# A change to a kernel

A Trainium2 kernel in raw Bass. Each change is traced through the code before it is run; then its result is given, and at the end why.

## The inputs

From the reference program:

~~~python
kernel_name = 'mk_conv_preact_d2_conv_nchw64_c0c82d'
~~~

The reference program's inputs, by name, type and shape:

~~~text
x: float32 [4, 64, 512, 512]
L0_conv_w: float32 [1, 1, 3]
L1_conv_dl1_w1: float32 [16, 16]
L1_conv_dl1_b1: float32 [16]
L1_conv_dl1_w2: float32 [144, 16]
L1_conv_dl1_b2: float32 [144]
L1_conv_dl2_w1: float32 [16, 16]
L1_conv_dl2_b1: float32 [16]
L1_conv_dl2_w2: float32 [400, 16]
L1_conv_dl2_b2: float32 [400]
L1_conv_fs_hid_w: float32 [144, 48]
L1_conv_fs_hid_b: float32 [144]
L1_conv_fs_dw_w: float32 [144, 3, 3]
L1_conv_fs_dw_b: float32 [144]
L1_conv_fs_ln_w: float32 [48]
L1_conv_fs_ln_b: float32 [48]
L1_conv_fs_out_w: float32 [48, 48]
L1_conv_fs_out_b: float32 [48]
L1_conv_last_w: float32 [64, 64]
L1_conv_last_b: float32 [64]
~~~

## The kernel

This version passes the check below. Parts that the changes do not touch are left out, as marked.

~~~python
from contextlib import ExitStack
import numpy as np
import concourse.bass as bass
from concourse import mybir
F32 = mybir.dt.float32
F16 = mybir.dt.float16
ALU = mybir.AluOpType
ACT = mybir.ActivationFunctionType
AX = mybir.AxisListType.X
C = 64
NL = 16
NF = C - NL
PS = 8
WIN = PS + 2
NWIN = WIN * WIN
PX = PS * PS
NSPEC = 128
NG = 2 * NSPEC + PX
HID_SCALE = 64.0
SPEC_SCALE = 8.0
LO = 64
SETK = 9 + 25 + 2
# ... lines 23 to 25 left out
QKB = 8
VB = 16
def spectral_rows():
    rows = []
# ... lines 30 to 41 left out
def dft_tables():
    rows = spectral_rows()
    y, x = np.meshgrid(np.arange(PS), np.arange(PS), indexing="ij")
    E = np.zeros((10, NG, NWIN + 1))
    inverse = np.zeros((NSPEC, PX))
# ... lines 47 to 91 left out
def bands(H):
    out = []
    n = -(-H // LB_ROWS)
    for i in range(n):
        r0, r1 = i * H // n, (i + 1) * H // n
# ... lines 97 to 100 left out
def program(nc, t):
    x, out, scratch = t["x"], t["out"], t["local_scratch"]
    B, _, H, W = x.shape
    HW = H * W
    HH = H // 2
    NPR = H // PS
    PW = W // PS
    NPAIR = PW // 2
    SR = 8
    NST = HH // SR
    NCH = NPAIR // 8
    NS1 = PW // 4
    NQK, NV = NF // QKB, NF // VB
    HWID = W // 2
    NRG = PS * HWID // 512
    RPG = PS // NRG
    BANDS = bands(H)
    NB = len(BANDS)
    assert W == 512 and NPAIR % 8 == 0 and NST % 2 == 0 and NS1 == 16 and NRG == 4
    ctx = ExitStack()
    with ctx:
        def sb(name, shape, dt=F32):
            return ctx.enter_context(nc.sbuf_tensor(name, shape, dt))
        def sem(name):
            return ctx.enter_context(nc.semaphore(name))
        banks = ctx.enter_context(nc.psum_tensor("banks", [128, 8, 512], F32))
        K = {n: sb(n, list(t[n].shape)) for n in ("center", "chan_avg", "identity", "inverse")}
# ... lines 128 to 134 left out
        ln_w = sb("ln_w", [2 * NF, 1])
# ... lines 136 to 140 left out
        final_w = sb("final_w", [128, 2, C])
        G = [sb(f"G_{part}", [NWIN + 1, NF, NG], F16) for part in ("hi", "lo")]
# ... lines 143 to 147 left out
        eps_ln = sb("eps_ln", [128, 1])
        s_const = sem("constants_loaded")
        s_set = sem("constants_set")
        sp_passed = sem("sync_passed_its_waits")
        early = ctx.enter_context(ExitStack())
        K["diagonals"] = early.enter_context(nc.sbuf_tensor("diagonals", [128, 138], F32))
        local_k = early.enter_context(nc.sbuf_tensor("local_k", [128, B * NL + 1, SETK], F32))
        with ExitStack() as st:
            for n in ("pair_avg", "quad_avg", "from_prev", "from_next", "pick_half0", "pick_half1",
                      "pick_freq", "pick_out", "side0", "side1", "ones_row", "w_scale", "bias_scale", "spread"):
                K[n] = st.enter_context(nc.sbuf_tensor(n, list(t[n].shape), F32))
            def sb1(name, shape):
                return st.enter_context(nc.sbuf_tensor(name, shape, F32))
            def sem1(name):
                return st.enter_context(nc.semaphore(name))
# ... lines 163 to 179 left out
            KB = sb1("KB", [NL, B, SETK])
# ... lines 181 to 201 left out
            with nc.Block() as block:
                @block.sync
                def _(sp):
# ... lines 205 to 234 left out
                    with sp.Fori(0, B) as b:
                        with sp.Fori(0, NST // 2) as n2:
                            for par in range(2):
                                sp.wait_ge(stat_done, b * NST + n2 * 2 + par + 1)
                                sp.sem_inc(sp_passed, 1)
# ... lines 240 to 242 left out
                def _(pool):
                    nc.gpsimd.memset(final_w[:, :, :], 0.0).then_inc(s_set, 1)
                    nc.gpsimd.memset(eps_gn[:, :], EPS_GN).then_inc(s_set, 1)
                    nc.gpsimd.memset(eps_ln[:, :], EPS_LN).then_inc(s_set, 1)
# ... lines 247 to 251 left out
                def _(pe):
                    pe.wait_ge(s_const, NCONST[0])
                    for n in range(NG // 32):
# ... lines 255 to 257 left out
                        kind = min(n * 32 // NSPEC, 2)
                        for j in range(32):
                            last = nc.tensor.matmul(banks[0:NWIN + 1, j // 8, (j % 8) * NF:(j % 8 + 1) * NF],
                                                    ebuf[:, j * (NWIN + 1):(j + 1) * (NWIN + 1)],
                                                    dw_wb[:, kind * NF:(kind + 1) * NF], start=True, stop=True)
                        last.then_inc(table_mm, 1)
                    last = nc.tensor.matmul(banks[0:2 * NF, 6, 0:C], out_w2[:, :, :].rearrange("m s c -> m (s c)"),
                                            last_wT[:, 0, :], start=True, stop=True)
                    last = nc.tensor.matmul(banks[:, 6, 100:101], last_wT[:, :, :].rearrange("m s c -> m (s c)"),
                                            out_b[:, :], start=True, stop=True)
                    last.then_inc(prep_pe, 1)
# ... lines 269 to 302 left out
                    for q in range(9):
                        last = nc.tensor.matmul(banks[0:NL, 6, 16 + q * B:16 + (q + 1) * B], w2T[0][:, q, :],
                                                hid[0][:, :], start=True, stop=True)
                    last.then_inc(prep_pe, 1)
# ... lines 307 to 310 left out
                    for q in range(25):
                        last = nc.tensor.matmul(banks[0:NL, 7, 16 + q * B:16 + (q + 1) * B], w2T[1][:, q, :],
                                                hid[1][:, :], start=True, stop=True)
                    last.then_inc(prep_pe, 1)
                    pe.wait_ge(prep_dve, 12)
                    for c in range(NL):
                        last = nc.tensor.matmul(banks[:, c // 3 % 6, c % 3 * B * SETK:(c % 3 + 1) * B * SETK],
                                                K["spread"][:, c * 128:(c + 1) * 128],
                                                KB[:, :, :].rearrange("p b q -> p (b q)"), start=True, stop=True)
                    last.then_inc(prep_pe, 1)
                @block.scalar
                def _(act):
# ... lines 323 to 332 left out
                    nc.scalar.activation(V["g"][:, :], V["t2"][:, :], ACT.Sigmoid).then_inc(prep_act, 1)
                    act.wait_ge(prep_dve, 8)
                    nc.scalar.activation(V["r2"][:, :], V["i2"][:, :], ACT.Sqrt).then_inc(prep_act, 1)
# ... lines 336 to 342 left out
                def _(dve):
                    v = nc.vector
                    dve.sem_inc(stat_done, 2)
                    steps = [0]
                    def link(ins):
                        steps[0] += 1
                        ins.then_inc(prep_chain, 1)
                        dve.wait_ge(prep_chain, steps[0])
# ... lines 351 to 366 left out
                    with dve.Fori(0, B) as b:
                        with dve.Fori(0, NST // 2) as n2:
                            for par in range(2):
                                n = n2 * 2 + par
                                dve.wait_ge(x_in[par], 16 * (b * (NST // 2) + n2) + 16)
# ... lines 372 to 376 left out
                    for b in range(B):
                        last = v.bn_aggr(mv[:, b, :], stats[:, b, :, :].rearrange("p n s -> p (n s)"))
# ... lines 379 to 399 left out
                    link(v.tensor_scalar(V["t1"][:, :], banks[:, 4, 32:32 + B], gate_w[:, 0:1], None, ALU.mult))
                    link(v.scalar_tensor_tensor(V["t1"][:, :], V["s"][:, :], gate_w[:, 1:2], V["t1"][:, :],
                                                ALU.mult, ALU.add))
                    link(v.scalar_tensor_tensor(V["t1"][:, :], banks[:, 4, 40:40 + B], gate_w[:, 2:3], V["t1"][:, :],
                                                ALU.mult, ALU.add))
                    done(v.tensor_scalar(V["t2"][:, :], V["t1"][:, :], 1.0 / HW, None, ALU.mult), 5)
# ... lines 406 to 446 left out
                    link(v.tensor_scalar(B49[:, :], AB[:, 1, :], K["ones_row"][:, :], None, ALU.add))
                    for b in range(B):
                        last = v.tensor_scalar(Bb[:, b, :], ones49[:, :], B49[:, b:b + 1], None, ALU.mult)
                    done(last, 10)
                    link(v.tensor_tensor(CS[:, :, :], H0[:, 3:5, :], H1[:, 3:5, :], ALU.add))
                    link(v.tensor_scalar(TOT[:, :], H0[:, 5, :], float(HW), None, ALU.mult))
                    for q in range(9):
# ... lines 454 to 457 left out
                        if dy:
                            link(v.tensor_tensor(dst, dst, side[:, 0, :], ALU.subtract))
                        if dx:
                            link(v.tensor_tensor(dst, dst, CS[:, 0 if dx > 0 else 1, :], ALU.subtract))
# ... lines 462 to 464 left out
                    v.tensor_scalar(in_a[:, :], AB[:, 0, :], K["ones_row"][:, :], None, ALU.add)
                    dve.wait_ge(prep_pe, 8)
                    for b in range(B):
                        link(v.tensor_scalar(bias_row[:, b, :], banks[0:NF + 1, b % 4, 0:3 * NF],
                                             K["bias_scale"][:, :], None, ALU.mult))
                        link(v.scalar_tensor_tensor(bias_row[:, b, :], hid_wb[:, :], K["w_scale"][:, :],
                                                    bias_row[:, b, :], ALU.mult, ALU.add))
                        v.tensor_copy(hid_m[0][LO:LO + NF + 1, b, :], bias_row[:, b, :])
                        link(v.tensor_copy(hid_m[0][0:NF + 1, b, :], bias_row[:, b, :]))
                        link(v.tensor_tensor(hid_m[1][0:NF + 1, b, :], bias_row[:, b, :], hid_m[0][0:NF + 1, b, :],
                                             ALU.subtract))
# ... lines 476 to 478 left out
                    link(v.tensor_tensor(PR[:, :, :], KB[:, :, 0:9], ST[:, :, :], ALU.mult))
                    link(v.tensor_reduce(pooled2[:, :], PR[:, :, :], AX, ALU.add))
                    done(v.tensor_scalar(pooled2s[:, :], pooled2[:, :], 1.0 / HW, None, ALU.mult), 11)
                    dve.wait_ge(prep_pe, 11)
                    for b in range(B):
                        v.tensor_tensor(KB[:, b, 9:34], banks[0:NL, 7, 16 + b:16 + 25 * B:B], b2[1][:, :], ALU.add)
                        v.tensor_copy(KB[:, b, 34:35], H0[:, 6, b:b + 1])
                        last = v.tensor_copy(KB[:, b, 35:36], H0[:, 7, b:b + 1])
                    done(last, 12)
# ... lines 488 to 491 left out
        with ExitStack() as st:
            def sb3(name, shape):
                return st.enter_context(nc.sbuf_tensor(name, shape, F32))
            def sem3(name):
                return st.enter_context(nc.semaphore(name))
# ... lines 497 to 515 left out
            with nc.Block() as block:
                def cells():
                    return [(n, n // NB, n % NB) for n in range(NSTEP)]
                def store_local(sp, k, n, b, c2):
                    ch, bd = n // NB, n % NB
                    r0, r1 = BANDS[bd][0]
                    sp.wait_ge(l_y2, k * NSTEP + n + 3)
                    sp.sem_inc(sp_passed, 1)
                    sp.dma_start(scratch[b, c2 * 2 + ch, r0:r1, :], y2[0:r1 - r0, n % 2, :]
                                 ).then_inc(l_st[n % 2], 16)
                @block.sync
                def _(sp):
                    sp.sem_inc(l_st[0], 1)
                    sp.sem_inc(l_st[1], 1)
                    with sp.Fori(0, B) as b:
                        with sp.Fori(0, NL // 2) as c2:
                            k = b * (NL // 2) + c2
                            for n, ch, bd in cells():
                                z0, z1 = BANDS[bd][2]
                                sp.wait_ge(l_z, k * NSTEP + n + 1)
                                sp.sem_inc(sp_passed, 1)
                                sp.dma_start(xl[0:z1 - z0, n % 2, :], x[b, c2 * 2 + ch, z0:z1, :]
                                             ).then_inc(l_in[n % 2], 16)
                                if n >= LAG:
                                    store_local(sp, k, n - LAG, b, c2)
                            for n in range(NSTEP - LAG, NSTEP):
                                store_local(sp, k, n, b, c2)
                    for n in (0, 1):
                        sp.wait_ge(l_st[n], 1 + 16 * (B * NL // 2) * NB)
                def y1_out(act, k, n):
# ... lines 546 to 548 left out
                    nc.scalar.copy(y1[0:a1 - a0, n % 2, 2:W + 2], banks[0:a1 - a0, n % 2, :]).then_inc(l_y1, 1)
                @block.scalar
                def _(act):
                    act.sem_inc(l_z, 2)
                    act.sem_inc(l_y1, 2)
                    act.wait_ge(l_set, 2)
                    with act.Fori(0, B) as b:
                        with act.Fori(0, NL // 2) as c2:
                            k = b * (NL // 2) + c2
                            for n, ch, bd in cells():
# ... lines 559 to 562 left out
                                nc.scalar.activation(zl[0:z1 - z0, n % 2, 1:W + 1], xl[0:z1 - z0, n % 2, :],
                                                     ACT.Identity, bias=taps[0:z1 - z0, ch, 35:36],
                                                     scale=taps[0:z1 - z0, ch, 34:35]).then_inc(l_z, 1)
# ... lines 566 to 568 left out
                @block.tensor
                def _(pe):
                    pe.sem_inc(l_p1, 2)
                    pe.sem_inc(l_p2, 2)
                    pe.wait_ge(l_set, 2)
                    def three(k, n):
                        ch, bd = n // NB, n % NB
                        (r0, r1), (a0, a1), (z0, z1) = BANDS[bd]
# ... lines 577 to 579 left out
                        for dx in range(3):
                            last = nc.tensor.matmul(banks[0:a1 - a0, n % 2, :],
                                                    T3[0:z1 - z0, ch, dx, off:off + a1 - a0],
                                                    zl[0:z1 - z0, n % 2, dx:dx + W], start=dx == 0, stop=dx == 2)
                        last.then_inc(l_p1, 1)
                    def five(k, n):
                        ch, bd = n // NB, n % NB
                        (r0, r1), (a0, a1), (z0, z1) = BANDS[bd]
                        pe.wait_ge(l_y1, k * NSTEP + n + 3)
                        pe.wait_ge(l_y2, k * NSTEP + n + 1)
                        off = r0 - a0
                        for dx in range(5):
                            last = nc.tensor.matmul(banks[0:r1 - r0, 2 + n % 2, :],
                                                    T5[0:a1 - a0, ch, dx, off:off + r1 - r0],
                                                    y1[0:a1 - a0, n % 2, dx:dx + W], start=dx == 0, stop=dx == 4)
                        last.then_inc(l_p2, 1)
                    with pe.Fori(0, B) as b:
                        with pe.Fori(0, NL // 2) as c2:
                            k = b * (NL // 2) + c2
# ... lines 599 to 605 left out
                @block.vector
                def _(dve):
                    v = nc.vector
                    for n in (0, 1):
                        v.memset(zl[:, n, :], 0.0)
                        last = v.memset(y1[:, n, :], 0.0)
                    last.then_inc(l_set, 2)
                    dve.sem_inc(l_y2, 2)
                    dve.sem_inc(l_chain, 1)
                    def matrices(cell, ch):
# ... lines 616 to 620 left out
                        for T, side, first in ((T3, 3, 0), (T5, 5, 9)):
                            for ky in range(side):
                                if ky:
                                    dve.wait_ge(l_chain, base + n)
                                for dx in range(side):
                                    s = 3 + ky - side // 2
                                    tap = taps[:, ch, first + ky * side + dx:first + ky * side + dx + 1]
                                    diagonal = K["diagonals"][:, s:s + 132]
                                    if ky == 0:
                                        i = v.tensor_scalar(T[:, ch, dx, :], diagonal, tap, None, ALU.mult)
                                    else:
                                        i = v.scalar_tensor_tensor(T[:, ch, dx, :], diagonal, tap, T[:, ch, dx, :],
                                                                   ALU.mult, ALU.add)
# ... lines 634 to 637 left out
                    def y2_out(k, n):
                        r0, r1 = BANDS[n % NB][0]
                        dve.wait_ge(l_p2, k * NSTEP + n + 3)
                        dve.wait_ge(l_st[n % 2], 16 * (k * NB + n // 2) + 1)
                        v.tensor_copy(y2[0:r1 - r0, n % 2, :], banks[0:r1 - r0, 2 + n % 2, :]).then_inc(l_y2, 1)
                    for _part in matrices(0, 0):
                        pass
                    with dve.Fori(0, B * NL // 2) as k:
                        for ch in range(2):
                            parts = matrices(2 * k + ch + 1, 1 - ch)
                            for n in range(ch * NB, (ch + 1) * NB):
                                next(parts, None)
                                if n == (ch + 1) * NB - 1:
                                    for _part in parts:
                                        pass
                                y2_out(k, n)
        early.close()
        band = sb("band", [NF + 1, WIN, W + 2])
        wins = sb("wins", [128, (W + 2) * WIN + 128 - NWIN], F16)
        hidden = [sb(f"hidden_{part}", [NWIN + 1, 3 * NF, PW], F16) for part in ("hi", "lo")]
# ... lines 658 to 666 stand in the diff
        ot = sb("ot", [128, PS, HWID])
        hid_cur = [sb(f"hid_cur_{part}", [128, 3 * NF], F16) for part in ("hi", "lo")]
        in_a_cur = sb("in_a_cur", [NF + 1, 1])
        a_cur = sb("a_cur", [128, 1])
# ... lines 671 to 676 stand in the diff
        wins_hi = sem("windows_high_parts")
        wins_lo = sem("windows_low_parts")
        s1_mm = sem("s1_products")
        s1_act = sem("hidden_high_parts")
        s1_dve = sem("hidden_low_parts")
        qk_mm = sem("qk_products")
        qk_act = sem("k_spectra_copied")
        qk_dve = sem("spectral_products")
        v_mm = sem("v_products")
        v_act = sem("v_copied")
        o_mm = sem("inverse_dft")
        o_act = sem("inverse_dft_copied")
        oc_mm = sem("centered")
        sq_act = sem("squared")
        var_mm = sem("variance")
        ln_act = sem("variance_log")
        r_act = sem("rstd_ready")
        vt_mm = sem("v_transposed")
        t_dve = sem("normed_ready")
        y_dve = sem("mixed_ready")
        fin_mm = sem("final_products")
        fin_dve = sem("final_sums")
        xr_in = sem("residual_x_in")
        y2_in = sem("local_branch_in")
# ... lines 701 to 718 stand in the diff
                nc.gpsimd.memset(band[:, :, :], 1.0).then_inc(m_set, 1)
# ... lines 720 to 727 stand in the diff
                pool.sem_inc(xa_done, 1)
                with pool.Fori(0, B) as b:
                    pool.wait_ge(cur_set, b + 1)
                    pool.sem_inc(pool_passed, 1)
                    with pool.Fori(0, NPR) as j:
                        k = b * NPR + j
                        after(pool, xr_in, 32 * (k + 1))
                        pool.sem_inc(pool_passed, 1)
                        nc.gpsimd.tensor_scalar(xa[:, :, :], xa[:, :, :], a_cur[:, :], c_cur[:, :],
                                                ALU.mult, ALU.add).then_inc(xa_done, 1)
            @block.sync
            def _(sp):
                for s in (xr_in, y2_in, stored):
                    sp.sem_inc(s, 1)
                sp.sem_inc(band_in, 1)
                sp.wait_ge(m_set, 8)
                def load_band(b, k, j, y0, n, at):
                    sp.dma_start(band[0:NF, at:at + n, 1:W + 1], x[b, NL:C, bass.ds(y0, n), :]
                                 ).then_inc(band_in, 16)
# ... lines 747 to 751 left out
                def load_rest(b, k, j):
                    after(sp, fin_dve, 4 * k)
                    sp.sem_inc(sp_passed, 1)
                    after(sp, fin_mm, 4 * k)
                    sp.sem_inc(sp_passed, 1)
                    for s in range(2):
                        sp.dma_start(xa[C * s:C * (s + 1), :, :],
                                     x[b, :, bass.ds(j * PS, PS), HWID * s:HWID * (s + 1)]).then_inc(xr_in, 16)
                        p = 2 * NF + NL * s
                        sp.dma_start(mixed[p:p + NL, :, :],
                                     scratch[b, :, bass.ds(j * PS, PS), HWID * s:HWID * (s + 1)]).then_inc(y2_in, 16)
                def store(b, k, j):
                    after(sp, fin_dve, 4 * (k + 1))
                    sp.sem_inc(sp_passed, 1)
                    for s in range(2):
                        sp.dma_start(out[b, :, bass.ds(j * PS, PS), HWID * s:HWID * (s + 1)],
                                     ot[C * s:C * (s + 1), :, :]).then_inc(stored, 16)
                def band_free(k):
                    after(sp, wins_lo, 4 * k)
                    sp.sem_inc(sp_passed, 1)
                with sp.Fori(0, B) as b:
                    k0 = b * NPR
                    band_free(k0)
                    set_row(0, "zeros")
                    set_row(WIN - 1, "ones")
                    sp.wait_ge(edge_rows_in, 64 * b + 32)
                    load_band(b, k0, 0, 0, PS + 1, 1)
                    band_free(k0 + 1)
                    set_row(0, "ones")
                    sp.wait_ge(edge_rows_in, 64 * b + 48)
                    load_band(b, k0 + 1, 1, PS - 1, WIN, 0)
# ... lines 783 to 799 stand in the diff
                sp.wait_ge(stored, 32 * B * NPR + 1)
            @block.tensor
            def _(pe):
                for s in (s1_mm, qk_mm, v_mm, o_mm, oc_mm, var_mm, vt_mm, fin_mm):
# ... lines 804 to 818 stand in the diff
                def split_product(to, ch, columns, o):
                    for n, (g, h) in enumerate(((0, 1), (0, 0), (1, 0))):
                        last = nc.tensor.matmul(to, G[g][:, ch, columns], hidden[h][:, o, :], start=n == 0, stop=n == 2)
                    return last
                def s2_qk(k, q):
                    if q == 0:
                        after(pe, s1_dve, 16 * k + 16)
                    elif q >= 2:
                        after(pe, qk_dve, 6 * k + q - 1)
                    for part in range(2):
                        for c in range(QKB):
                            ch = q * QKB + c
                            last = split_product(banks[:, q % 2 * 2 + part, c * PW:(c + 1) * PW], ch,
                                                 slice(part * NSPEC, (part + 1) * NSPEC), part * NF + ch)
                    last.then_inc(qk_mm, 1)
                def s2_v(k, r):
# ... lines 835 to 841 stand in the diff
                                             slice(2 * NSPEC, NG), 2 * NF + ch)
# ... lines 843 to 876 stand in the diff
                        after(pe, y2_in, 32 * (k + 1))
# ... lines 878 to 958 stand in the diff
                    for i in range(4):
                        window_hi(b * NPR, i)
                    rows_of_batch(act, b, row)
            @block.vector
            def _(dve):
                v = nc.vector
                for s in (wins_lo, s1_dve, qk_dve, t_dve, y_dve, fin_dve):
                    dve.sem_inc(s, 1)
                def window_lo(k, i):
                    after(dve, wins_hi, 4 * k + i + 1)
                    lo, hi = window_part(i)
                    v.scalar_tensor_tensor(window_at(LO, lo, hi), band[:, :, lo:hi].rearrange("p y x -> p x y"),
                                           in_a_cur[:, :], window_at(0, lo, hi), ALU.mult, ALU.subtract
# ... lines 972 to 978 stand in the diff
                    v.scalar_tensor_tensor(mixed[0:2 * NF, :, 64 * c:64 * (c + 1)],
                                           normed[:, :].rearrange("p (y x) -> p y x", y=PS), ln_b[:, :],
                                           banks[0:2 * NF, BVT, :].rearrange("p (y x) -> p y x", y=PS),
                                           ALU.add, ALU.mult).then_inc(y_dve, 1)
                def final(k, f):
                    if f == 0:
                        after(dve, xa_done, k + 1)
# ... lines 986 to 1013 stand in the diff
                        v.tensor_copy(hid_cur[part][:, :], hid_m[part][:, bass.ds(b, 1), :].rearrange("p b o -> p (b o)"))
                    v.tensor_copy(in_a_cur[:, :], in_a[:, bass.ds(b, 1)])
                    v.tensor_copy(a_cur[:, :], res_a[:, bass.ds(b, 1)])
                    v.tensor_copy(c_cur[:, :], res_c[:, bass.ds(b, 1)]).then_inc(cur_set, 1)
                    for i in range(4):
                        window_lo(b * NPR, i)
                    rows_of_batch(dve, b, row)
def kernel(**inputs):
    import numpy as _np
    import concourse.bacc as _bacc
    from concourse import mybir as _mybir
    from concourse.bass_utils import run_bass_kernel_spmd as _run
    def a(name):
        return _np.asarray(inputs[name])
    def twice(v):
        return _np.concatenate([v, v]).reshape(-1, 1)
    table, inverse = dft_tables()
    arrays = dict(shape_constants())
    arrays["inverse"] = inverse
    arrays["dft"] = table.reshape(NG // 32, 10, 32 * (NWIN + 1))
    B, _, H, W = a("x").shape
# ... lines 1035 to 1038 left out
    for n, side in ((1, 3), (2, 5)):
        pre = f"L1_conv_dl{n}_"
        arrays[f"mlp{n}_w1T"] = a(pre + "w1").T
        arrays[f"mlp{n}_b1"] = a(pre + "b1").reshape(NL, 1)
        arrays[f"mlp{n}_w2T"] = a(pre + "w2").reshape(NL, side * side, NL).transpose(2, 1, 0)
# ... lines 1044 to 1046 left out
    arrays["ln_w"] = twice(a("L1_conv_fs_ln_w"))
# ... lines 1048 to 1055 left out
    t = {n: nc.dram_tensor(f"in_{n}_dram", v.shape, f32, kind="ExternalInput").ap() for n, v in arrays.items()}
    t["out"] = nc.dram_tensor("out_0_dram", (B, C, H, W), f32, kind="ExternalOutput").ap()
    t["local_scratch"] = nc.dram_tensor("local_scratch", (B, NL, H, W), f32, kind="Internal").ap()
# ... lines 1059 to 1061 left out
~~~

## The check

Each version is built for the chip and then run in the instruction-level simulator with its race detector on. The run must end, and the outputs must be finite and agree with the reference within bounds. A version can fail by a data race, a semaphore race, a deadlock, NaN or inf, wrong values, a read of memory that it has not written, or a refusal by the build. The simulator fills memory that was never written with NaN and refuses most reads of bytes that still belong to an earlier tile. The race detector takes semaphore waits and drains, with what follows from them, as order. Queue order serves between TensorE's matmuls and transposes, except in the row-tile case below; on another engine it does not order a compute instruction's write after an earlier compute instruction's read, whatever the distance. It also counts as data races, when nothing orders them, two engines on one PSUM bank and 32-partition quadrant, reads included; two matmuls from different row tiles of one tiling mode into one bank and quadrant; and two Pool instructions in which different Q7 cores both read or both write the same 16 partitions, the cores being counted from each operand's start partition. A wait on an engine's compute instruction covers its earlier compute instructions. Most reads of SBUF or PSUM bytes last written under another tensor's name are refused, padding included.

## Change 1, to the kernel above

~~~diff
--- before.py
+++ after.py
@@ -658,9 +658,9 @@
         prod = sb("prod", [NSPEC, NPAIR, 2, NF])
         vpix = sb("vpix", [PX, NPAIR, 2, NF])
         kspec = sb("kspec", [NSPEC, 2, QKB * PW])
-        osb = sb("osb", [128, 512])
-        sq = sb("sq", [128, 512])
-        rstd = sb("rstd", [2 * NF, 512])
+        osb = sb("osb", [128, NCH, 512])
+        sq = sb("sq", [128, 2, 512])
+        rstd = sb("rstd", [2 * NF, 2, 512])
         normed = sb("normed", [2 * NF, 512])
         mixed = sb("mixed", [128, PS, HWID])
         xa = sb("xa", [128, PS, HWID])
@@ -671,6 +671,7 @@
         c_cur = sb("c_cur", [128, 1])
         m_set = sem("main_tiles_set")
         band_in = sem("band_in")
+        pe_passed = sem("pe_passed_its_waits")
         pool_passed = sem("pool_passed_its_waits")
         edge_rows_in = sem("edge_rows_of_band_in")
         cur_set = sem("batch_coefficients_set")
@@ -701,18 +702,47 @@
         xa_done = sem("residual_scaled")
         stored = sem("output_stored")
         BO, BOC, BVAR, BVT = 4, 5, 6, 7
+        BCEN = (BOC, BO)
+        BFIN = (BVAR, BVT)
         def after(eng, s, count):
             eng.wait_ge(s, count + 1)
+        BLOCKS = [f"s{m}" for m in range(NS1)] + [f"q{q}" for q in range(NQK)] + [f"v{r}" for r in range(NV)]
+        PLAN = {"s1": ["o0"], "s2": ["f0"], "s4": ["o1"], "s5": ["f1"], "s7": ["o2"], "s8": ["f2"],
+                "s10": ["o3"], "s11": ["f3"], "s13": ["c0"], "s15": ["c1", "r0", "t0"],
+                "q1": ["r1"], "q2": ["c2", "t1"], "q3": ["r2", "c3"], "q4": ["r3", "t2"], "q5": ["t3"]}
+        PLAN_ACT = {"s1": ["o0"], "s4": ["o1"], "s7": ["o2"], "s10": ["o3"], "s13": ["c0"], "s15": ["c1", "r0"],
+                    "q1": ["r1", "w0"], "q2": ["c2", "w1"], "q3": ["r2", "c3"], "q4": ["r3"],
+                    "q5": ["w2"], "v0": ["w3"]}
+        PLAN_DVE = {"s2": ["f0"], "s5": ["f1"], "s8": ["f2"], "s11": ["f3"],
+                    "q0": ["n0"], "q1": ["n1"], "q2": ["w0"], "q3": ["w1", "n2"], "q4": ["n3"], "q5": ["w2"],
+                    "v0": ["w3"]}
         def rows_of_batch(eng, b, row):
             k0 = b * NPR
-            row(k0, None, True)
-            with eng.Fori(1, NPR - 1) as j:
-                row(k0 + j, k0 + j - 1, True)
-            row(k0 + (NPR - 1), k0 + (NPR - 2), False)
-            row(None, k0 + (NPR - 1), False)
+            row(k0, None, None, True)
+            row(k0 + 1, k0, None, True)
+            with eng.Fori(2, NPR - 1) as j:
+                row(k0 + j, k0 + j - 1, k0 + j - 2, True)
+            row(k0 + (NPR - 1), k0 + (NPR - 2), k0 + (NPR - 3), False)
+            row(None, k0 + (NPR - 1), k0 + (NPR - 2), False)
+            row(None, None, k0 + (NPR - 1), False)
+        def run_row(plan, main, steps, k, kl, kf, following):
+            for block in BLOCKS:
+                if k is not None:
+                    main[block[0]](k, int(block[1:]))
+                for step in plan.get(block, ()):
+                    kind, n = step[0], int(step[1:])
+                    if kind == "f":
+                        if kf is not None:
+                            steps[kind](kf, n)
+                    elif kind == "w":
+                        if following:
+                            steps[kind](k + 1, n)
+                    elif kl is not None:
+                        steps[kind](kl, n)
         def window_part(i):
             return i * (W // 4), (i + 1) * (W // 4) + (2 if i == 3 else 0)
-        PART_BEHIND = {4: 0, 8: 1, 12: 2, 15: 3}
+        def s1_slot(m):
+            return (m + 1) % 2 * 2
         with nc.Block() as block:
             @block.gpsimd
             def _(pool):
@@ -720,8 +750,8 @@
                 nc.gpsimd.memset(hidden[0][:, :, :], 1.0).then_inc(m_set, 1)
                 nc.gpsimd.memset(hidden[1][:, :, :], 0.0).then_inc(m_set, 1)
                 nc.gpsimd.memset(wins[:, :], 0.0).then_inc(m_set, 1)
-                nc.gpsimd.memset(osb[:, :], 0.0).then_inc(m_set, 1)
-                nc.gpsimd.memset(sq[:, :], 0.0).then_inc(m_set, 1)
+                nc.gpsimd.memset(osb[:, :, :], 0.0).then_inc(m_set, 1)
+                nc.gpsimd.memset(sq[:, :, :], 0.0).then_inc(m_set, 1)
                 pool.wait_ge(m_set, 6)
                 nc.gpsimd.memset(band[:, :, 0:1], 0.0).then_inc(m_set, 1)
                 nc.gpsimd.memset(band[:, :, W + 1:W + 2], 0.0).then_inc(m_set, 1)
@@ -783,17 +813,19 @@
                     band_free(k0 + 2)
                     load_band(b, k0 + 2, 2, 2 * PS - 1, WIN, 0)
                     load_rest(b, k0, 0)
-                    with sp.Fori(3, NPR - 1) as j:
+                    band_free(k0 + 3)
+                    load_band(b, k0 + 3, 3, 3 * PS - 1, WIN, 0)
+                    with sp.Fori(4, NPR - 1) as j:
                         band_free(k0 + j)
                         load_band(b, k0 + j, j, j * PS - 1, WIN, 0)
-                        store(b, k0 + j - 3, j - 3)
-                        load_rest(b, k0 + j - 2, j - 2)
+                        store(b, k0 + j - 4, j - 4)
+                        load_rest(b, k0 + j - 3, j - 3)
                     j = NPR - 1
                     band_free(k0 + j)
                     set_row(WIN - 1, "zeros")
                     sp.wait_ge(edge_rows_in, 64 * b + 64)
                     load_band(b, k0 + j, j, j * PS - 1, WIN - 1, 0)
-                    for j in range(NPR - 3, NPR):
+                    for j in range(NPR - 4, NPR):
                         store(b, k0 + j - 1, j - 1)
                         load_rest(b, k0 + j, j)
                     store(b, k0 + NPR - 1, NPR - 1)
@@ -804,15 +836,17 @@
                     pe.sem_inc(s, 1)
                 pe.wait_ge(m_set, 8)
                 def s1(k, m):
-                    if m == 0:
-                        after(pe, v_act, 3 * k)
+                    if m == 1:
+                        pe.wait_ge(v_act, 3 * k + 2)
                     elif m >= 2:
                         after(pe, s1_dve, 16 * k + m - 1)
                     after(pe, wins_lo, 4 * k + min(m // 4 + 1 + (m % 4 == 3), 4))
+                    if m == 0:
+                        pe.wait_ge(v_act, 3 * k - 1 + 2)
                     for i in range(4):
                         x0 = (4 * m + i) * PS
                         for part in range(2):
-                            last = nc.tensor.matmul(banks[:, m % 2 * 2 + i // 2, i % 2 * 3 * NF:(i % 2 + 1) * 3 * NF],
+                            last = nc.tensor.matmul(banks[:, s1_slot(m) + i // 2, i % 2 * 3 * NF:(i % 2 + 1) * 3 * NF],
                                                     wins[:, x0 * WIN:x0 * WIN + 128], hid_cur[part][:, :],
                                                     start=part == 0, stop=part == 1)
                     last.then_inc(s1_mm, 1)
@@ -835,7 +869,7 @@
                     if r < 2:
                         after(pe, qk_dve, 6 * k + 5 + r)
                     else:
-                        after(pe, v_act, 3 * k + 1)
+                        pe.wait_ge(v_act, 3 * k + 1 + 2)
                     for c in range(VB):
                         ch = r * VB + c
                         last = split_product(banks[0:PX, r % 2 * 2 + c // 8, c % 8 * PW:(c % 8 + 1) * PW], ch,
@@ -843,34 +877,35 @@
                     last.then_inc(v_mm, 1)
                 def chunk_out(bank, i):
                     return banks[0:2 * NF, bank, :].rearrange("p (y i x) -> p y i x", y=PS, i=8)[:, :, i, :]
-                def norm_step(k, m):
-                    c, step = m // 4, m % 4
-                    if step == 0:
-                        if c == 0:
-                            after(pe, fin_dve, 4 * k)
-                        after(pe, o_act, 4 * k + c)
-                        for i in range(8):
-                            last = nc.tensor.matmul(chunk_out(BO, i),
-                                                    prod[:, 8 * c + i, :, :].rearrange("p s c -> p (s c)"),
-                                                    K["inverse"][:, :].rearrange("p (y x) -> p y x", y=PS),
-                                                    start=True, stop=True)
-                        last.then_inc(o_mm, 1)
-                    elif step == 1:
-                        after(pe, o_act, 4 * k + c + 1)
-                        after(pe, t_dve, 4 * k + c)
-                        nc.tensor.matmul(banks[:, BOC, :], K["center"][:, :], osb[:, :],
-                                         start=True, stop=True).then_inc(oc_mm, 1)
-                    elif step == 2:
-                        after(pe, sq_act, 4 * k + c + 1)
-                        after(pe, ln_act, 4 * k + c)
-                        after(pe, y_dve, 4 * k + c)
-                        nc.tensor.matmul(banks[:, BVAR, :], K["chan_avg"][:, :], sq[:, :],
-                                         start=True, stop=True).then_inc(var_mm, 1)
-                        for i in range(8):
-                            last = nc.tensor.transpose(chunk_out(BVT, i),
-                                                       vpix[:, 8 * c + i, :, :].rearrange("p s c -> p (s c)"),
-                                                       K["identity"][:, :].rearrange("p (y x) -> p y x", y=PS))
-                        last.then_inc(vt_mm, 1)
+                def inverse_dft(k, c):
+                    after(pe, t_dve, 4 * k)
+                    after(pe, o_act, 4 * k + c)
+                    for i in range(8):
+                        last = nc.tensor.matmul(chunk_out(BO, i),
+                                                prod[:, 8 * c + i, :, :].rearrange("p s c -> p (s c)"),
+                                                K["inverse"][:, :].rearrange("p (y x) -> p y x", y=PS),
+                                                start=True, stop=True)
+                    last.then_inc(o_mm, 1)
+                def center(k, c):
+                    after(pe, o_act, 4 * k + (c + 1 if c == 0 else NCH))
+                    after(pe, t_dve, 4 * k + max(c - 1, 0))
+                    nc.tensor.matmul(banks[:, BCEN[c % 2], :], K["center"][:, :], osb[:, c, :],
+                                     start=True, stop=True).then_inc(oc_mm, 1)
+                def variance(k, c):
+                    if c == 0:
+                        after(pe, fin_dve, 4 * k)
+                    after(pe, ln_act, 4 * k + c)
+                    after(pe, sq_act, 4 * k + c + 1)
+                    nc.tensor.matmul(banks[:, BVAR, :], K["chan_avg"][:, :], sq[:, c % 2, :],
+                                     start=True, stop=True).then_inc(var_mm, 1)
+                def transpose_v(k, c):
+                    after(pe, y_dve, 4 * k + c)
+                    pe.sem_inc(pe_passed, 1)
+                    for i in range(8):
+                        last = nc.tensor.transpose(chunk_out(BVT, i),
+                                                   vpix[:, 8 * c + i, :, :].rearrange("p s c -> p (s c)"),
+                                                   K["identity"][:, :].rearrange("p (y x) -> p y x", y=PS))
+                    last.then_inc(vt_mm, 1)
                 def final(k, f):
                     if f == 0:
                         after(pe, y_dve, 4 * k + 4)
@@ -878,81 +913,64 @@
                         after(pe, ln_act, 4 * k + 4)
                     elif f >= 2:
                         after(pe, fin_dve, 4 * k + f - 1)
-                    nc.tensor.matmul(banks[:, BO if f % 2 == 0 else BVAR, :],
-                                     final_w[:, :, :].rearrange("p s c -> p (s c)"),
+                    nc.tensor.matmul(banks[:, BFIN[f % 2], :], final_w[:, :, :].rearrange("p s c -> p (s c)"),
                                      mixed[:, f * RPG:(f + 1) * RPG, :].rearrange("p r x -> p (r x)"),
                                      start=True, stop=True).then_inc(fin_mm, 1)
-                def row(k, kl, following):
-                    for m in range(NS1):
-                        if k is not None:
-                            s1(k, m)
-                        if kl is not None:
-                            norm_step(kl, m)
-                    for q in range(NQK):
-                        if k is not None:
-                            s2_qk(k, q)
-                        if kl is not None and 1 <= q <= NRG:
-                            final(kl, q - 1)
-                    for r in range(NV):
-                        if k is not None:
-                            s2_v(k, r)
+                def row(*which):
+                    run_row(PLAN, {"s": s1, "q": s2_qk, "v": s2_v},
+                            {"o": inverse_dft, "c": center, "r": variance, "t": transpose_v, "f": final}, *which)
                 with pe.Fori(0, B) as b:
                     pe.wait_ge(cur_set, b + 1)
                     rows_of_batch(pe, b, row)
             def hidden_at(part, m):
                 return hidden[part][0:NWIN, :, 4 * m:4 * m + 4].rearrange("p o (b t) -> p b t o", b=2)
             def hidden_from(m):
-                return banks[0:NWIN, m % 2 * 2:m % 2 * 2 + 2, 0:6 * NF].rearrange("p b (t o) -> p b t o", t=2)
+                return banks[0:NWIN, s1_slot(m):s1_slot(m) + 2, 0:6 * NF].rearrange("p b (t o) -> p b t o", t=2)
             def window_at(p, lo, hi):
                 return wins[p:p + NF + 1, lo * WIN:hi * WIN].rearrange("p (x y) -> p x y", y=WIN)
             @block.scalar
             def _(act):
                 nc.scalar.preload_act_table_set("natural_log_exp_and_others")
-                for s in (wins_hi, s1_act, qk_act, v_act, o_act, sq_act, ln_act, r_act):
+                for s in (wins_hi, s1_act, qk_act, o_act, sq_act, ln_act, r_act):
                     act.sem_inc(s, 1)
+                act.sem_inc(v_act, 2)
                 def window_hi(k, i):
                     if i == 0:
                         after(act, band_in, 16 * (k + 1))
                     lo, hi = window_part(i)
                     nc.scalar.activation(window_at(0, lo, hi), band[:, :, lo:hi].rearrange("p y x -> p x y"),
                                          ACT.Copy, scale=in_a_cur[:, :]).then_inc(wins_hi, 1)
-                def norm_step(k, m):
-                    c, step = m // 4, m % 4
-                    if step == 0:
-                        after(act, o_mm, 4 * k + c + 1)
-                        nc.scalar.copy(osb[0:2 * NF, :], banks[0:2 * NF, BO, :]).then_inc(o_act, 1)
-                    elif step == 1:
-                        after(act, oc_mm, 4 * k + c + 1)
-                        nc.scalar.activation(sq[0:2 * NF, :], banks[0:2 * NF, BOC, :], ACT.Square).then_inc(sq_act, 1)
-                    elif step == 2:
-                        after(act, var_mm, 4 * k + c + 1)
-                        after(act, t_dve, 4 * k + c)
-                        nc.scalar.activation(rstd[:, :], banks[0:2 * NF, BVAR, :], ACT.Ln, bias=eps_ln[0:2 * NF, :]
-                                             ).then_inc(ln_act, 1)
-                        after(act, ln_act, 4 * k + c + 1)
-                        nc.scalar.activation(rstd[:, :], rstd[:, :], ACT.Exp, scale=-0.5).then_inc(r_act, 1)
-                def row(k, kl, following):
-                    for m in range(NS1):
-                        if k is not None:
-                            after(act, s1_mm, 16 * k + m + 1)
-                            nc.scalar.activation(hidden_at(0, m), hidden_from(m), ACT.Copy, scale=1 / HID_SCALE
-                                                 ).then_inc(s1_act, 1)
-                        if following and m in PART_BEHIND:
-                            window_hi(k + 1, PART_BEHIND[m])
-                        if kl is not None:
-                            norm_step(kl, m)
-                    if k is None:
-                        return
-                    for q in range(NQK):
-                        after(act, qk_mm, 6 * k + q + 1)
-                        after(act, qk_dve, 6 * k + max(q - 1, 0))
-                        nc.scalar.copy(kspec[:, q % 2, :], banks[:, q % 2 * 2 + 1, :]).then_inc(qk_act, 1)
-                    for r in range(NV):
-                        after(act, v_mm, 3 * k + r + 1)
-                        nc.scalar.activation(vpix[:, :, :, r * VB:(r + 1) * VB].rearrange("p i s c -> p c s i"),
-                                             banks[0:PX, r % 2 * 2:r % 2 * 2 + 2, :]
-                                             .rearrange("p b (c s i) -> p (b c) s i", s=2, i=NPAIR),
-                                             ACT.Copy, scale=1 / SPEC_SCALE).then_inc(v_act, 1)
+                def hidden_hi(k, m):
+                    after(act, s1_mm, 16 * k + m + 1)
+                    nc.scalar.activation(hidden_at(0, m), hidden_from(m), ACT.Copy, scale=1 / HID_SCALE
+                                         ).then_inc(s1_act, 1)
+                def copy_k(k, q):
+                    after(act, qk_mm, 6 * k + q + 1)
+                    after(act, qk_dve, 6 * k + max(q - 1, 0))
+                    nc.scalar.copy(kspec[:, q % 2, :], banks[:, q % 2 * 2 + 1, :]).then_inc(qk_act, 1)
+                def copy_v(k, r):
+                    after(act, v_mm, 3 * k + r + 1)
+                    nc.scalar.activation(vpix[:, :, :, r * VB:(r + 1) * VB].rearrange("p i s c -> p c s i"),
+                                         banks[0:PX, r % 2 * 2:r % 2 * 2 + 2, :]
+                                         .rearrange("p b (c s i) -> p (b c) s i", s=2, i=NPAIR),
+                                         ACT.Copy, scale=1 / SPEC_SCALE).then_inc(v_act, 1)
+                def copy_o(k, c):
+                    after(act, o_mm, 4 * k + c + 1)
+                    nc.scalar.copy(osb[0:2 * NF, c, :], banks[0:2 * NF, BO, :]).then_inc(o_act, 1)
+                def square(k, c):
+                    after(act, oc_mm, 4 * k + c + 1)
+                    nc.scalar.activation(sq[0:2 * NF, c % 2, :], banks[0:2 * NF, BCEN[c % 2], :], ACT.Square
+                                         ).then_inc(sq_act, 1)
+                def inverse_deviation(k, c):
+                    after(act, var_mm, 4 * k + c + 1)
+                    after(act, t_dve, 4 * k + max(c - 1, 0))
+                    nc.scalar.activation(rstd[:, c % 2, :], banks[0:2 * NF, BVAR, :], ACT.Ln,
+                                         bias=eps_ln[0:2 * NF, :]).then_inc(ln_act, 1)
+                    after(act, ln_act, 4 * k + c + 1)
+                    nc.scalar.activation(rstd[:, c % 2, :], rstd[:, c % 2, :], ACT.Exp, scale=-0.5).then_inc(r_act, 1)
+                def row(*which):
+                    run_row(PLAN_ACT, {"s": hidden_hi, "q": copy_k, "v": copy_v},
+                            {"o": copy_o, "c": square, "r": inverse_deviation, "w": window_hi}, *which)
                 act.wait_ge(m_set, 8)
                 with act.Fori(0, B) as b:
                     act.wait_ge(cur_set, b + 1)
@@ -972,7 +990,8 @@
                                            ).then_inc(wins_lo, 1)
                 def norm(k, c):
                     after(dve, r_act, 4 * k + c + 1)
-                    v.scalar_tensor_tensor(normed[:, :], banks[0:2 * NF, BOC, :], ln_w[:, :], rstd[:, :],
+                    after(dve, y_dve, 4 * k + c)
+                    v.scalar_tensor_tensor(normed[:, :], banks[0:2 * NF, BCEN[c % 2], :], ln_w[:, :], rstd[:, c % 2, :],
                                            ALU.mult, ALU.mult).then_inc(t_dve, 1)
                     after(dve, t_dve, 4 * k + c + 1)
                     after(dve, vt_mm, 4 * k + c + 1)
@@ -986,28 +1005,22 @@
                         after(dve, stored, 32 * k)
                     after(dve, fin_mm, 4 * k + f + 1)
                     rows = slice(f * RPG, (f + 1) * RPG)
-                    v.tensor_tensor(ot[:, rows, :], banks[:, BO if f % 2 == 0 else BVAR, :]
+                    v.tensor_tensor(ot[:, rows, :], banks[:, BFIN[f % 2], :]
                                     .rearrange("p (r x) -> p r x", r=RPG), xa[:, rows, :], ALU.add).then_inc(fin_dve, 1)
-                def row(k, kl, following):
-                    for m in range(NS1):
-                        if k is not None:
-                            after(dve, s1_act, 16 * k + m + 1)
-                            v.scalar_tensor_tensor(hidden_at(1, m), hidden_from(m), 1 / HID_SCALE, hidden_at(0, m),
-                                                   ALU.mult, ALU.subtract).then_inc(s1_dve, 1)
-                        if following and m in PART_BEHIND:
-                            window_lo(k + 1, PART_BEHIND[m])
-                        if kl is not None and m % 4 == 3:
-                            norm(kl, m // 4)
-                    for q in range(NQK):
-                        if k is not None:
-                            after(dve, qk_mm, 6 * k + q + 1)
-                            after(dve, qk_act, 6 * k + q + 1)
-                            v.tensor_tensor(prod[:, :, :, q * QKB:(q + 1) * QKB].rearrange("p i s c -> p c s i"),
-                                            banks[:, q % 2 * 2, :].rearrange("p (c s i) -> p c s i", s=2, i=NPAIR),
-                                            kspec[:, q % 2, :].rearrange("p (c s i) -> p c s i", s=2, i=NPAIR),
-                                            ALU.mult).then_inc(qk_dve, 1)
-                        if kl is not None and 1 <= q <= NRG:
-                            final(kl, q - 1)
+                def hidden_lo(k, m):
+                    after(dve, s1_act, 16 * k + m + 1)
+                    v.scalar_tensor_tensor(hidden_at(1, m), hidden_from(m), 1 / HID_SCALE, hidden_at(0, m),
+                                           ALU.mult, ALU.subtract).then_inc(s1_dve, 1)
+                def spectral_product(k, q):
+                    after(dve, qk_mm, 6 * k + q + 1)
+                    after(dve, qk_act, 6 * k + q + 1)
+                    v.tensor_tensor(prod[:, :, :, q * QKB:(q + 1) * QKB].rearrange("p i s c -> p c s i"),
+                                    banks[:, q % 2 * 2, :].rearrange("p (c s i) -> p c s i", s=2, i=NPAIR),
+                                    kspec[:, q % 2, :].rearrange("p (c s i) -> p c s i", s=2, i=NPAIR),
+                                    ALU.mult).then_inc(qk_dve, 1)
+                def row(*which):
+                    run_row(PLAN_DVE, {"s": hidden_lo, "q": spectral_product, "v": lambda k, r: None},
+                            {"n": norm, "f": final, "w": window_lo}, *which)
                 dve.wait_ge(m_set, 8)
                 with dve.Fori(0, B) as b:
                     for part in range(2):
~~~

### Trace

1. Hunks in order.
 - `osb` gains a chunk axis (NCH = 4), and `sq` and `rstd` gain 2 slots.
 - New semaphore `pe_passed`. `BCEN=(5,4)`, `BFIN=(6,7)`.
 - Three plans, `run_row`, and a three-deep `rows_of_batch` (k, kl = k-1, kf = k-2). `s1_slot` swaps bank pairs.
 - Pool memsets cover the new shapes.
 - Sync stores row j-4 and loads rest j-3.
 - PE: new v_act waits; norm steps split into o, c, r, t; finals go to banks 6/7.
 - ACT and DVE follow the plans. `v_act` starts at 2. `norm` gains a `y_dve` wait.

2. Space. Growth is 6144+2048+2048 = 10240 bytes.
 - Printed tiles: G 61440, band 20560, wins 10336, hidden 36864, prod 12288, vpix 12288, kspec 4096, osb 8192, sq 4096, rstd 4096, normed 2048, mixed/xa/ot 24576, hid_cur 576. That is 201456.
 - `final_w` adds 512 and the four constants about 1.5 KB. `hid_m` adds at most about 2.3 KB, since `c % 3 * B * SETK` in one bank forces B ≤ 4.
 - The sum is near 205.8 KB against about 212,800 bytes. Several small declarations are left out, so the exact total cannot be formed, but about 7 KB remains for them.

3. Banks 0-3. Is each pair free when PE writes it?
 - s1 m=0 uses 2,3, and m=15 uses 0,1. q0 (0,1) waits `s1_dve` 16k+16, which also covers q1 (2,3). q2 waits count 6k+1. v0 and v1 wait 6k+5 and 6k+6.
 - v2 (0,1) waits `3 * k + 1 + 2`: v_act starts at 2, so this means copy r=0 of row k.
 - Next row: s1 m=0 (2,3) last held v1 of row k-1, count 3k-1, waited as `3 * k - 1 + 2`. m=1 (0,1) held v2, count 3k, waited as 3k+2.
 - At k=0 the waits are 1 and 2, both met by `act.sem_inc(v_act, 2)`. `hidden_from` uses the same `s1_slot`.

4. `hidden` is rewritten by ACT while v2 matmuls of the previous row read it? `after(act, s1_mm, 16*k+m+1)` covers earlier PE work. DVE follows through `s1_act`.

5. Bank 4.
 - `inverse_dft` waits `t_dve` 4k (norm 3 of the previous row was the last bank 4 reader) and `o_act` 4k+c.
 - Center 1 (bank 4) waits `o_act` 4k+4, so all four copies have left it. Center 3 waits `t_dve` 4k+2, i.e. norm 1.
 - Bank 5: center 0 waits t_dve 4k, center 2 waits 4k+1 (norm 0). The squares on those banks precede the `r_act` that norm waited for.

6. Bank 6: f0 moved here from bank 4, and the `ln_act` wait stands at f=0. Does f0 overwrite a bank that Ln 3 still reads?
 - f0 waits `y_dve` 4k+4. That norm waited `r_act` 4k+4, and Exp waits on its own Ln. The chain orders it.
 - f2 waits fin_dve 4k+1. Variance 0 of kl waits `fin_dve` 4kl, i.e. all finals of kl-1. Later variances wait `ln_act` 4k+c.

7. Bank 7. f1 follows the y_dve wait of f0, so the last transpose has been read; f3 waits fin_dve 4k+2. In s15, r0 precedes t0, so fin_dve 4kl already holds for t0. Later transposes wait `y_dve` 4k+c. `pe_passed` is only incremented, so no wait can be met wrongly by it.

8. Slots.
 - `sq[0]` for c=2: ACT waits oc_mm 4k+3, and PE issues c2 after r0. c=3: center 3 comes after r1.
 - `rstd[c%2]` waits t_dve 4k+max(c-1,0): c=2 needs norm 0, c=3 norm 1, and c=0,1 need the whole previous row. The same waits cover the older Exp write.
 - `osb[c]` is rewritten after an o_mm that PE issues behind the old centers. Pool zeroes all chunks, so partitions 96-127 are written.
 - `normed` is rewritten after `after(dve, y_dve, 4*k+c)`.

9. `vpix` in the drain row, where no s1 waits v_act. Center 0 waits `o_act` 4k+1. ACT issues that copy behind copy_v r=2, and a wait on an engine's compute instruction covers its earlier compute instructions. Reuse is safe: copy_v waits v_mm, behind t3 on PE. `prod` is read by s10 and rewritten after qk_mm 6k+1; its contents were covered by v1's qk_dve wait.

10. `wins` and `band`. `w0` on ACT follows copy_k(k,1), which waited qk_mm 6k+2, past every s1 of the row. DVE's w0 follows product q2. `band` reload waits wins_lo 4k, and each lo part waited its hi part.

11. `mixed` and `xa`. DVE passes f3 at s11 (fin_mm 4kf+4) before n0 writes `mixed`. `load_rest(k)` waits fin_dve and fin_mm 4k; final waits y2_in and xa_done. Batch coefficients are replaced only after DVE's last final, behind fin_mm, xa_done and earlier wins_lo consumers.

12. Deadlock in the q blocks.
 - ACT r0 needs var_mm 1, from PE s15. DVE n0 needs r0 and t0: present.
 - PE q1/r1 needs ln 1 and sq 2: present. DVE n1 then stalls for t1, which PE reaches at q2 needing qk_dve 6k+1, t_dve 1 and y_dve 1, all reached before n1.
 - PE q3 needs 6k+2 (before n1), c3 needs t_dve 2 (the first half of n1). n2 stalls for t2 at PE q4, which needs 6k+3 and y_dve 2. n3 stalls for t3 at q5, needing 6k+4 and y_dve 3. No cycle.

13. Sync.
 - j=4: band_free needs windows of row 3, made in row 2; store(0) needs finals of row 0, at row 2's s11; load_rest(1) serves finals in row 3.
 - A middle trip for row k: finals of k-2 need load_rest(k-2) at j=k+1, behind wins_lo 4(k+1), made in row k-1.
 - ACT w0 in row k needs band k+1, behind store(k-4) at most.
 - Tail: the loop ends with store NPR-6 and rest NPR-5. Then stores NPR-5..NPR-2 and rests NPR-4..NPR-1, then the last store. The two drain rows finish kl = NPR-1 and kf = NPR-1. Counts are contiguous across batches.

14. Operands. Norm takes one PSUM input, matmul outputs stay in one bank, and Pool touches only SBUF. `3 * k - 1 + 2` passes through -1 in a register expression at k=0, but its value is 1.

15. Weighing. No fault was found. The riskiest new access is final f0 into bank 6 behind Ln 3; `after(pe, y_dve, 4 * k + 4)` closes it through r_act and ln_act. What remains is the unseen part of the space total and the lowering of the expression. The forecast is a pass.

Verdict before the run: it passes the check (chance of passing: 84 in 100).

### Result

The version passed the check.

## Why change 1 passed

A near version failed with a data race:

~~~text
RaceCondition: Single-core race (core 0)
WRITE(normed) without proper synchronization with prior op READ(normed) which is DVE instruction #4002, but this WRITE is only synchronized with DVE instructions through #4001.
[cut]
~~~

From that version to this one:

~~~diff
--- before.py
+++ after.py
@@ -838,10 +838,10 @@
                 def s1(k, m):
                     if m == 1:
-                        after(pe, v_act, 3 * k)
+                        pe.wait_ge(v_act, 3 * k + 2)
                     elif m >= 2:
                         after(pe, s1_dve, 16 * k + m - 1)
                     after(pe, wins_lo, 4 * k + min(m // 4 + 1 + (m % 4 == 3), 4))
                     if m == 0:
-                        pe.wait_ge(v_act, 3 * k)
+                        pe.wait_ge(v_act, 3 * k - 1 + 2)
                     for i in range(4):
                         x0 = (4 * m + i) * PS
@@ -870,5 +870,5 @@
                         after(pe, qk_dve, 6 * k + 5 + r)
                     else:
-                        after(pe, v_act, 3 * k + 1)
+                        pe.wait_ge(v_act, 3 * k + 1 + 2)
                     for c in range(VB):
                         ch = r * VB + c
@@ -932,6 +932,7 @@
             def _(act):
                 nc.scalar.preload_act_table_set("natural_log_exp_and_others")
-                for s in (wins_hi, s1_act, qk_act, v_act, o_act, sq_act, ln_act, r_act):
+                for s in (wins_hi, s1_act, qk_act, o_act, sq_act, ln_act, r_act):
                     act.sem_inc(s, 1)
+                act.sem_inc(v_act, 2)
                 def window_hi(k, i):
                     if i == 0:
@@ -990,4 +991,5 @@
                 def norm(k, c):
                     after(dve, r_act, 4 * k + c + 1)
+                    after(dve, y_dve, 4 * k + c)
                     v.scalar_tensor_tensor(normed[:, :], banks[0:2 * NF, BCEN[c % 2], :], ln_w[:, :], rstd[:, c % 2, :],
                                            ALU.mult, ALU.mult).then_inc(t_dve, 1)
~~~

The easiest place to break is `normed`, which keeps a single slot. In `norm`, one DVE instruction writes it and the `mixed` multiply reads it. The next chunk then overwrites it.

In the old order PE waited `after(pe, y_dve, 4 * k + c)` before the variance matmul of chunk c. `r_act` therefore implied that the previous read was done. The change moves that wait to `transpose_v`, while `variance` waits only for `ln_act`, `sq_act` and, at c = 0, `fin_dve`. Of DVE's semaphores `inverse_deviation` waits only for `t_dve`, which is incremented before the read. For c = 1, r1 stands at q1 and t1 at q2, so `r_act` 4k+2 says nothing about `y_dve` 4k+1. DVE waits for `vt_mm` only after the write.

The line `after(dve, y_dve, 4 * k + c)` restores the order. The near version lacks it, and its message names exactly this: WRITE(normed) against READ(normed), DVE #4002, with synchronization only through #4001. The message does not give the chunk; c = 1 is likely. The deciding rule is the check's: queue order on an engine other than TensorE does not order a compute instruction's write after an earlier compute instruction's read. The race's effect on a chip is not run.

The trace in hindsight. The forecast was right. Step 8 decided it: "`normed` is rewritten after `after(dve, y_dve, 4*k+c)`" is the closing line. It is one clause, and it does not say that moving PE's `y_dve` wait out of the variance step made the line necessary. Step 15 named f0 on bank 6 as the riskiest access, while the near run broke on `normed`.

The byte sum 201456 and the growth 10240 recount correctly. Step 2 rested partly on left-out declarations; the pass settles that doubt, and also that the expression `3 * k - 1 + 2` builds.

To carry over. When a wait moves from one step of an engine to a later one, list every single-slot buffer, those of other engines included, that relied on it transitively. Check that its next write, even on the reader's own DVE queue, is still ordered after the last read by a wait or an explicit drain.
